# A change to a kernel

A Trainium2 kernel in raw Bass. Each change is traced through the code before it is run; then its result is given, and at the end why.

## The inputs

From the reference program:

~~~python
kernel_name = 'mk_seq_postln_d2_jaxref_r8_f2ff0c'
~~~

The reference program's inputs, by name, type and shape:

~~~text
L0_attn_x: float32 [2, 1024, 128]
L0_attn_Wq: float32 [128, 128]
L0_attn_bq: float32 [128]
L0_attn_Wk: float32 [128, 128]
L0_attn_bk: float32 [128]
L0_attn_Wv: float32 [128, 128]
L0_attn_bv: float32 [128]
L0_attn_Wo: float32 [128, 128]
L0_attn_bo: float32 [128]
L0_ffn_Wr: float32 [128, 8]
L0_ffn_br: float32 [8]
L0_ffn_W1: float32 [8, 128, 256]
L0_ffn_b1: float32 [8, 256]
L0_ffn_W2: float32 [8, 256, 128]
L0_ffn_b2: float32 [8, 128]
L1_attn_q_a: float32 [16, 128, 64]
L1_attn_q_b: float32 [16, 64, 8]
L1_attn_k_a: float32 [16, 128, 64]
L1_attn_k_b: float32 [16, 64, 8]
L1_attn_v_w: float32 [128, 128]
L1_attn_v_b: float32 [128]
L1_attn_o_w: float32 [128, 128]
L1_attn_o_b: float32 [128]
L1_ffn_q_w: float32 [128, 128]
L1_ffn_q_b: float32 [128]
L1_ffn_k_w: float32 [128, 64]
L1_ffn_k_b: float32 [64]
L1_ffn_v_w: float32 [128, 64]
L1_ffn_v_b: float32 [64]
L1_ffn_o_w: float32 [128, 128]
L1_ffn_o_b: float32 [128]
L1_ffn_router_w: float32 [128, 8]
L1_ffn_router_b: float32 [8]
L1_ffn_w1: float32 [8, 128, 256]
L1_ffn_b1: float32 [8, 256]
L1_ffn_w2: float32 [8, 256, 128]
L1_ffn_b2: float32 [8, 128]
~~~

## The kernel

This version passes the check below. Parts that the changes do not touch are left out, as marked.

~~~python
from contextlib import ExitStack
import concourse.bass as bass
from concourse import mybir
ALU = mybir.AluOpType
ACT = mybir.ActivationFunctionType
AX = mybir.AxisListType
F32 = mybir.dt.float32
BF16 = mybir.dt.bfloat16
U32 = mybir.dt.uint32
I32 = mybir.dt.int32
P = 128
B, S, D = 2, 1024, 128
T = B * S
NT = T // P
TB = S // P
H = 16
NH = B * H
E = 8
F = 2 * D
FB = F // P
CH = 512
NCH = T // CH
TPC = CH // P
CB = NCH // B
UNITS = NCH * E
# ... lines 26 to 30 left out
FOURS = [range(h, h + 4) for h in range(0, H, 4)]
# ... lines 32 to 36 left out
class Attention:
    def __init__(self, layer, head_dim, scale_dim, causal):
        self.layer = layer
        self.hd = head_dim
        self.width = H * head_dim
# ... lines 42 to 45 left out
        self.causal = causal
        if causal:
# ... lines 48 to 60 left out
                [(1, 0), (2, 0), (3, 0), (4, 0), (0, 0), (4, 1), (0, 1), (0, 2), (0, 3)],
                [(6, 0), (8, 0), (7, 0), (8, 1), (5, 1), (5, 0), (7, 1), (5, 2), (5, 3)]]
            self.adds = 3
        else:
            self.by_query = [[(i, 4 * c, 4)] for i in range(TB) for c in range(2)]
            self.maxima = 2
            self.by_key = [[(j, 4 * half, 4, 2 * half + j % 2)] for two in range(0, TB, 2) for half in range(2)
                           for j in range(two, two + 2)]
            self.masked = ()
            self.batches = [range(c, c + 4) for c in range(0, 16, 4)]
            self.pv_order = [[(c, 0) for c in batch] for batch in self.batches]
            self.adds = 1
        self.chunks = len(self.by_key)
    def query_diagonal(self, c):
        return self.causal and c < 2
ATTENTIONS = [Attention(0, 8, 8, True), Attention(1, 8, 8, True), Attention(2, 4, 4, False)]
class Head:
    def __init__(self, g):
        self.g = g
        self.a = ATTENTIONS[g // NH]
        self.n = g % NH
        self.b, self.h = self.n // H, self.n % H
        self.slot = g % RING
        self.first_of_group = self.n % self.a.group == 0
# ... lines 85 to 97 stand in the diff
            self.query_rows = slice(64 * half, 64 * half + QUERY_ROWS)
            self.key_rows = slice(64 * half, 64 * half + 64)
            self.max_row = 64 * half + QUERY_ROWS
    def batch_of(self, c):
        return next(k for k, batch in enumerate(self.a.batches) if c in batch)
    def probs_place(self, c):
        return c if self.a.causal else c % 8
HEADS = [Head(g) for g in range(3 * NH)]
RUNS = (range(0, NH), range(NH, 3 * NH))
CHUNKS = [sum(hd.a.chunks for hd in HEADS[:g]) for g in range(3 * NH + 1)]
BATCHES = [sum(len(hd.a.batches) for hd in HEADS[:g]) for g in range(3 * NH + 1)]
GROUP = [sum(hd.ends_group for hd in HEADS[:g]) for g in range(3 * NH + 1)]
GROUPS = [[hd for hd in HEADS if GROUP[hd.g] == i] for i in range(GROUP[-1])]
ADDS = [sum(heads[0].a.adds for heads in GROUPS[:i]) for i in range(len(GROUPS) + 1)]
def pv_before(g, c):
    if not HEADS[g].a.causal and c >= 8:
        return BATCHES[g] + (c - 8) // 4 + 1
    if g == 0:
        return 0
    if HEADS[g - 1].a.causal:
        return BATCHES[g - 1] + HEADS[g - 1].batch_of(c) + 1
    return BATCHES[g - 1] + (c + 8) // 4 + 1
def queries_upto(run, g, c):
    if g + AHEAD >= run.stop:
        return CHUNKS[run.stop]
    there, here = HEADS[g + AHEAD].a.chunks, HEADS[g].a.chunks
# ... lines 124 to 127 left out
def at_head(g, k):
    return (0, g, k) if g < NH else (2, g, k)
def at_unit(f, m, half):
    return (1 + 2 * f, m, half)
PLACES = ([at_head(g, k) for g in RUNS[0] for k in range(2)]
          + [at_unit(0, m, half) for m in range(UNITS) for half in range(2)]
          + [at_head(g, k) for g in RUNS[1] for k in range(len(HEADS[g].a.batches))]
# ... lines 135 to 140 left out
def put_attention_out(L, b, place, at=range(10)):
    c0, c1 = BY_SEQUENCE[b]
    k = 2 * L + 1
    at = [later(place, i) for i in at]
# ... lines 145 to 158 left out
def put_routing(f, b, place, at=range(9)):
# ... lines 160 to 172 left out
def item(L, c, w):
    return 2 * NCH + 2 * NCH * (L - 1) + 2 * c + w
def item_of(i):
    return 1 + (i - 2 * NCH) // (2 * NCH), i // 2 % NCH, i % 2
def put_stores(L, b, g, at_once, first=0):
    left = [("store", L, b, four, p) for four in range(first, len(FOURS)) for p in range(PARTS)]
    while left:
        n = at_once.pop(0) if at_once else 1
        put(at_head(g, 0), *left[:n])
# ... lines 182 to 191 left out
for c, g in enumerate((4, 6, 8, 10)):
    put(at_head(g, 1), ("bias", 0, c))
put_routing(0, 0, put_attention_out(0, 0, at_head(17, 1), (0, 1, 2, 4, 5, 7, 8, 10, 11, 12)),
# ... lines 195 to 205 left out
put_next_qkv(3, at_head(32, 0))
put(at_head(36, 1), ("bias", 1, 2))
put(at_head(37, 1), ("bias", 1, 3))
put_stores(1, 1, 38, [2, 1])
place = put_attention_out(1, 0, at_head(49, 1))
# ... lines 211 to 213 left out
place = put_attention_out(1, 1, at_head(65, 1), (0, 1, 4, 5, 7, 8, 10, 12, 13, 16))
# ... lines 215 to 217 left out
put_routing(1, 0, put_attention_out(2, 0, at_head(82, 1), (0, 1, 4, 5, 8)), (0, 1, 2, 4, 7, 8, 9, 12, 13))
# ... lines 219 to 225 left out
TAKEN = {step: i + 1 for i, step in enumerate(THROUGH_BANK)}
ROOTS = [step for place in PLACES for step in BETWEEN[place] if step[0] == "root"]
NORMS = [step for place in PLACES for step in BETWEEN[place] if step[0] == "norm"]
ROOT_OF = {(step[1], c): i + 1 for i, step in enumerate(ROOTS) for c in step[2]}
NORM_OF = {step[1:]: i + 1 for i, step in enumerate(NORMS)}
STATS = [step for place in PLACES for step in BETWEEN[place] if step[0] == "stats"]
STATS_OF = {step[1:]: i + 1 for i, step in enumerate(STATS)}
# ... lines 233 to 235 left out
BIAS_OF = {step[1:]: i + 1 for i, step in enumerate(BIASES)}
assert [step[1] for step in THIRDS] == list(range(2 * NCH, 6 * NCH))
def build(nc, inp, out):
    ctx = ExitStack()
    with ctx:
        def sb(name, shape, dt=F32):
            return ctx.enter_context(nc.sbuf_tensor(name, shape, dt))
        sems = {}
        def sem(name):
            if name not in sems:
                sems[name] = ctx.enter_context(nc.semaphore(name))
            return sems[name]
        qk_dram = [nc.dram_tensor(f"qk_parts_{a.layer}", (B, 2, a.width, PARTS * PARTS, S), BF16, kind="Internal").ap()
                   for a in ATTENTIONS]
        x = sb("x", [P, NT, D])
        xT = sb("xT", [P, T])
        x_plus = sb("x_plus", [P, NT, D])
        acc = sb("acc", [P, NT, D])
# ... lines 254 to 259 left out
        sums = sb("sums", [P, 2, CH])
# ... lines 261 to 269 left out
        a_tok = sb("a_tok", [P, NT, D])
# ... lines 271 to 287 left out
        ident = sb("ident", [P, P])
        ident16 = sb("ident16", [P, P], BF16)
        mask16 = sb("mask16", [P, 4, P], BF16)
        w_sb = {n: sb("sb_" + n, list(ap.shape)) for n, (ap, _) in inp.items()
                if n not in ("x", "q_aT", "k_aT", "k_b")}
        w_sb["q_aT"] = acc[0:RANK]
        w_sb["k_aT"] = acc[RANK:P]
        w_sb["k_b"] = sb("sb_k_b", [P, H, D // H])[RANK:P]
        w_eff = [sb("wq_eff", [P, D]), sb("wk_eff", [P, D])]
        bank = [ctx.enter_context(nc.psum_tensor(f"bank{i}", [P, CH], F32)) for i in range(8)]
        S1 = [bank[0], bank[1], bank[6]]
        S2 = [bank[2], bank[3], bank[5]]
        SUM = bank[4]
        Y = [bank[5], bank[6]]
        SHARED = bank[7]
        FIRST = [bank[2], bank[3], bank[6], bank[7]]
# ... lines 304 to 314 left out
        def pieces(n):
            into, of = w_sb[n][:], inp[n][0]
            if len(of.shape) < 3 or of.shape[1] * of.shape[2] <= P or n in groups["low_rank"]:
# ... lines 318 to 320 left out
        def loaded(eng, g):
            eng.wait_ge(sem(f"loaded_{g}"), 16 * sum(len(pieces(n)) for n in groups[g]))
# ... lines 323 to 329 left out
        def qkv_weights(a):
            if a.layer == 0:
                return w_sb["wqT0"][:], w_sb["wkT0"][:], w_sb["wvT0"][:], w_sb["bv0"], w_sb["bq0"], w_sb["bk0"]
            if a.layer == 1:
                return w_eff[0][:], w_eff[1][:], w_sb["wvT1"][:], w_sb["bv1"], None, None
            return w_sb["wq2"][:], w_sb["wk2"][:], w_sb["wv2"][:], w_sb["bv2"], w_sb["bq2"], w_sb["bk2"]
# ... lines 336 to 344 left out
        def at_place_before(run, g, k):
            here = at_head(g, k)
            return None if here == at_head(run.start, 0) else later(here, -1)
# ... lines 348 to 352 left out
        def _(sp):
# ... lines 354 to 357 left out
            def store_part(L, b, four, p):
                a = ATTENTIONS[L]
                of_heads = slice(a.hd * FOURS[four][0], a.hd * (FOURS[four][-1] + 1))
                for w in range(2):
# ... lines 362 to 366 left out
                    if L > 0 and four == 0 and p == 0:
                        sp.wait_ge(sem("part3"), item(L, BY_SEQUENCE[b][-1], w) + 1 - 2 * NCH)
# ... lines 369 to 373 left out
            def load_head(g):
                hd = HEADS[g]
# ... lines 376 to 378 left out
                if a.causal:
# ... lines 380 to 385 left out
                for i, into in enumerate(hd.data_rows):
# ... lines 387 to 389 left out
            def load_max(g):
                hd = HEADS[g]
# ... lines 392 to 394 left out
            def between(place):
                for kind, *which in BETWEEN[place]:
                    if kind == "store":
                        store_part(*which)
            def head(run, g):
                hd = HEADS[g]
# ... lines 401 to 404 left out
                for k in range(len(hd.a.batches)):
                    between(at_head(g, k))
# ... lines 407 to 415 left out
            for piece in load("low_rank") + load("out0"):
# ... lines 417 to 445 left out
            for c in range(NCH):
# ... lines 447 to 449 left out
            sp.wait_ge(sem("stored"), 16 * NCH)
        @block.gpsimd
        def _(pool):
# ... lines 453 to 461 left out
            nc.gpsimd.memset(ident[:], 0.0).then_inc(sem("identity"), 1)
            pool.wait_ge(sem("identity"), 1)
            nc.gpsimd.affine_select(out=ident[:], in_=ident[:], compare_op=ALU.not_equal, fill=1.0, base=0,
# ... lines 465 to 489 left out
            def between(place):
                for kind, *which in BETWEEN[place]:
                    if kind == "bias":
                        L, c = which
                        if L == 0:
                            loaded(pool, "out0")
                            pool.wait_ge(sem(f"loaded_x{c}"), 16)
                        else:
                            loaded(pool, "attn1")
                            pool.wait_ge(sem("normed"), NORM_OF[(2, c)])
                        nc.gpsimd.tensor_tensor(x_plus[:, tiles(c), :], x[:, tiles(c), :],
                                                w_sb[f"bo{L}"][:].unsqueeze(1).to_broadcast([P, TPC, D]), ALU.add
                                                ).then_inc(sem("biased"), 1)
                    if kind == "third":
                        L, c, w = item_of(which[0])
                        third(which[0], L, w, tokens(c)).then_inc(sem("part3"), 1)
                    if kind == "root":
                        k, chunks = which
                        group = slice(TPC * chunks[0], TPC * (chunks[-1] + 1))
                        pool.wait_ge(sem("var"), STATS_OF[(k, chunks[-1])])
                        link(nc.gpsimd.tensor_scalar(rstd[:, group], mean_var[:, group, 1], LN_EPS, None, ALU.add))
                        link(nc.gpsimd.tensor_tensor(rstd[:, group], rstd[:, group], minus_half[:, group], ALU.pow))
                        link(nc.gpsimd.tensor_tensor(shift[:, group], mean_var[:, group, 0], rstd[:, group], ALU.mult))
                        nc.gpsimd.tensor_scalar(shift[:, group], shift[:, group], -1.0, None, ALU.mult
                                                ).then_inc(sem("rstd"), 1)
                    if kind == "route_gate":
                        route_gate(*which)
# ... lines 517 to 522 left out
            def take_v(g):
                hd = HEADS[g]
                a = hd.a
                ge(pool, "pv", BATCHES[max(g - RING + 1, 0)])
                if a.layer == 0 and hd.n == 0:
                    pool.wait_ge(sem("v_first"), NCH)
# ... lines 529 to 547 left out
            def add_quarters(i):
# ... lines 549 to 552 left out
                if not a.causal:
# ... lines 554 to 563 left out
            def mask(g, which):
                c = HEADS[g].a.masked[which]
                p = probs[:, HEADS[g].probs_place(c), :].rearrange("p (t q) -> p t q", q=P)
# ... lines 567 to 569 left out
            def head(run, g):
                hd = HEADS[g]
                if hd.a.causal:
# ... lines 573 to 575 left out
                for k in range(len(hd.a.batches)):
                    if k == 1 and g > run.start and HEADS[g - 1].ends_group:
                        add_quarters(GROUP[g - 1])
                    if k == 1 and hd.a.causal:
                        mask(g, 1)
                    before = at_place_before(run, g, k)
                    if before is not None:
                        between(before)
                if g + AHEAD < run.stop:
                    split_max(g + AHEAD)
            for m, (b, w, c) in enumerate(items_first):
                if w == 1:
                    third(m, 0, w, tokens(CB * b + c)).then_inc(sem("third_k"), 1)
            for f, run in enumerate(RUNS):
# ... lines 590 to 596 left out
                for m in range(UNITS):
                    for half in range(2):
                        between(at_unit(f, m, half))
        @block.scalar
        def _(act):
            def transposed_first(chunks):
                for c in chunks:
                    act.wait_ge(sem("xT_ps"), c + 1)
                    nc.scalar.activation(xT[:, tokens(c)], bank[c % 2][:], ACT.Copy).then_inc(sem("xT_first"), 1)
            def second(i, L, w, t):
# ... lines 607 to 610 left out
                    taken(act, "qk", i)
                nc.scalar.activation(parts[w][0:wd, 1, t], rest[0:wd, i % 4, :], ACT.Copy).then_inc(sem("part2"), 1)
            def bias_of(L, w):
                bias = qkv_weights(ATTENTIONS[L])[4 + w]
                return {} if bias is None else {"bias": bias[0:ATTENTIONS[L].width, :]}
            def part1_first(m):
                b, w, c = items_first[m]
                act.wait_ge(sem("qk_ps"), m + 1)
                nc.scalar.activation(parts[w][:, 0, tokens(CB * b + c)], FIRST[m % 4][:], ACT.Identity, **bias_of(0, w)
                                     ).then_inc(sem("part1"), 1)
            def second_first(m):
                b, w, c = items_first[m]
                second(m, 0, w, tokens(CB * b + c))
            def qkv_first():
                for b in range(B):
                    transposed_first(BY_SEQUENCE[b])
                    if b == 0:
                        loaded(act, "bias0")
                    m = 4 * b
                    part1_first(m)
                    part1_first(m + 1)
                    second_first(m)
                    part1_first(m + 2)
                    second_first(m + 1)
# ... lines 635 to 643 stand in the diff
                    if kind == "aT":
                        L, c = which
                        full(act, step)
                        nc.scalar.activation(aT[0:ATTENTIONS[L].width, tokens(c)], SHARED[0:ATTENTIONS[L].width, :],
                                             ACT.Copy).then_inc(sem("taken"), 1)
                    if kind == "mla":
                        full(act, step)
                        nc.scalar.activation(xT[:, tokens(which[1])], SHARED[:], ACT.Identity,
                                             bias=w_sb["bo2"][:, 0:1]).then_inc(sem("taken"), 1)
                    if kind == "norm":
                        k, c = which
                        act.wait_ge(sem("rstd"), ROOT_OF[(k, c)])
                        for t in range(TPC * c, TPC * (c + 1)):
                            ins = nc.scalar.activation(x[:, t, :], x_plus[:, t, :], ACT.Identity,
                                                       bias=shift[:, t:t + 1], scale=rstd[:, t:t + 1])
                        ins.then_inc(sem("normed"), 1)
                    if kind == "xT":
                        full(act, step)
                        nc.scalar.activation(xT[:, tokens(which[1])], SHARED[:], ACT.Copy).then_inc(sem("taken"), 1)
                    if kind == "gateT":
                        full(act, step)
                        nc.scalar.activation(gateT[:, tokens(which[1])], SHARED[0:E, :], ACT.Copy
                                             ).then_inc(sem("taken"), 1)
                    if kind == "gb":
                        full(act, step)
                        nc.scalar.activation(acc[:, tiles(which[1]), :],
                                             SHARED[:].rearrange("p (t d) -> p t d", d=D), ACT.Copy
                                             ).then_inc(sem("taken"), 1)
                    if kind == "qk":
                        L, c, w = item_of(which[0])
                        wd = ATTENTIONS[L].width
                        loaded(act, f"attn{L}")
# ... lines 676 to 688 left out
                        nc.scalar.activation(into, into, ACT.Exp).then_inc(sem("route_exp"), 1)
            def rows(g):
                act.wait_ge(sem("neg_ps"), g + 1)
                ge(act, f"max_in{g % RING}", 16 * (g // RING))
                nc.scalar.activation(neg_rows[:, g % RING, :], neg_ps, ACT.Copy).then_inc(sem("neg_rows"), 1)
            def take_sums(i):
                act.wait_ge(sem("pv"), BATCHES[GROUPS[i][-1].g + 1])
                ge(act, "out", i - 1)
                nc.scalar.activation(sums[:, i % 2, :], SUM[:], ACT.Copy).then_inc(sem("sums"), 1)
            def take_out(i):
                a = GROUPS[i][0].a
                act.wait_ge(sem("out"), i + 1)
                ge(act, "total", ADDS[max(i - 1, 0)])
                nc.scalar.activation(by_quarter[:, i % 2, :, :, 0:a.group * a.dv],
                                     SHARED[:].rearrange("p (t g c) -> p t g c", t=4, g=4)[:, :, :, 0:a.group * a.dv],
                                     ACT.Copy).then_inc(sem("by_quarter"), 1)
            def head(run, g):
                hd = HEADS[g]
                group_done = g > run.start and HEADS[g - 1].ends_group
                for k, batch in enumerate(hd.a.batches):
                    for c in batch:
                        i = CHUNKS[g] + c
                        act.wait_ge(sem("scores_k"), i + 1)
                        ge(act, "pv", pv_before(g, c))
# ... lines 713 to 719 stand in the diff
                    if k == 0 and group_done:
                        take_sums(GROUP[g - 1])
                    if k == 1 and group_done:
                        take_out(GROUP[g - 1])
            def experts(f, last):
                def hid(m):
                    at = UNITS * f + m
                    act.wait_ge(sem("hid_ps"), at + 1)
                    if m >= 2:
                        act.wait_ge(sem("y_ps"), at - 1)
                    for fb in range(FB):
                        e = m % E
                        nc.scalar.activation(hidden[:, m % 2, fb, :], bank[2 * (m % 2) + fb][:],
                                             ACT.Relu if f == 0 else ACT.Gelu,
                                             bias=w_sb[f"b1_{f}"][:, FB * e + fb:FB * e + fb + 1]
                                             ).then_inc(sem("hid"), 1)
                loaded(act, f"ffn{f}")
                take_sums(last)
                hid(0)
                take_out(last)
                for m in range(UNITS):
                    if m + 1 < UNITS:
                        hid(m + 1)
                    between(at_unit(f, m, 0))
                    between(at_unit(f, m, 1))
            act.wait_ge(sem("identity"), 2)
            nc.scalar.activation(sums[:, 0, 0:1], ident[:, 0:1], ACT.Copy).then_inc(sem("table"), 1)
# ... lines 747 to 752 stand in the diff
        @block.vector
        def _(dve):
            linked = [0]
            def link(ins):
                linked[0] += 1
                ins.then_inc(sem("vector_chain"), 1)
                dve.wait_ge(sem("vector_chain"), linked[0])
            def v_out(a, c, ps):
                bv = qkv_weights(a)[3]
                for t in range(TPC):
                    tile = TPC * c + t
                    ins = nc.vector.tensor_tensor(
                        v_of(a)[:, H * (tile // TB):H * (tile // TB + 1), tile % TB, 1:a.dv],
                        ps[:, P * t:P * t + a.width].rearrange("p (h d) -> p h d", h=H),
                        bv[:].rearrange("p (h d) -> p h d", h=H), ALU.add)
                return ins
            def second_rest(i, L, w, t, ps):
                wd = ATTENTIONS[L].width
                bias = qkv_weights(ATTENTIONS[L])[4 + w]
                dve.wait_ge(sem("part1"), i + 1)
                if L > 0:
                    ge(dve, "part3", i - 3 - 2 * NCH)
                elif i >= 4:
                    dve.wait_ge(sem(("third_q", "third_k")[w]), i % 2 + 1)
                if bias is None:
# ... lines 778 to 780 left out
            def qkv_first():
# ... lines 782 to 790 left out
                for b in range(B):
# ... lines 792 to 798 left out
                    for cv in BY_SEQUENCE[b]:
                        dve.wait_ge(sem("v_ps"), cv + 1)
                        v_out(ATTENTIONS[0], cv, bank[4 + cv % 2]).then_inc(sem("v_first"), 1)
            def find_max(i):
                g, c = query_chunk(i)
                hd = HEADS[g]
# ... lines 805 to 812 left out
                else:
                    at = 0
                    for t, first, count in a.by_query[c]:
                        which = (1 if a.causal else 0) + first // 4
                        ins = nc.vector.tensor_reduce(tile_max[:, hd.slot, t, which:which + 1],
                                                      s1[:, at:at + P * count], AX.X, ALU.max)
                        at += P * count
                ins.then_inc(sem("max_taken"), 1)
                if c == a.chunks - 1:
                    dve.wait_ge(sem("max_taken"), CHUNKS[g + 1])
                    ge(dve, "neg_parts", 4 * (g - RING + 1))
                    nc.vector.tensor_reduce(neg_max[:, hd.slot, :], tile_max[:, hd.slot, :, 0:a.maxima], AX.X, ALU.max,
                                            negate=True).then_inc(sem("neg_max"), 1)
            def normalise(i):
                first = GROUPS[i][0]
                a, G, h = first.a, first.a.group, first.h
                o = total[:, i % 2, :, 0:G * a.dv].rearrange("p t (g d) -> p t g d", g=G)
                dve.wait_ge(sem("total"), ADDS[i + 1])
                nc.vector.reciprocal(den_inv[:, i % 2, :, 0:G], o[:, :, :, 0]).then_inc(sem("normalised"), 1)
                dve.wait_ge(sem("normalised"), 2 * i + 1)
                nc.vector.tensor_tensor(
                    a_tok[:, of_sequence(first.b), a.hd * h:a.hd * (h + G)].rearrange("p t (g d) -> p t g d", g=G),
                    o[:, :, :, 1:a.dv], den_inv[:, i % 2, :, 0:G].unsqueeze(3).to_broadcast([P, TB, G, a.hd]),
                    ALU.mult).then_inc(sem("normalised"), 1)
            def head(run, g, found):
                hd = HEADS[g]
                for k, batch in enumerate(hd.a.batches):
                    for c in batch:
                        upto = queries_upto(run, g, c)
                        for i in range(found, upto):
# ... lines 843 to 851 stand in the diff
                return found
            def layer_sum(k, c):
                t = tiles(c)
                f = k // 2 - 1
                dve.wait_ge(sem("y_taken"), UNITS * f + E * (c + 1))
                xt = x[:, t, :].rearrange("p t d -> p (t d)")
                xp = x_plus[:, t, :].rearrange("p t d -> p (t d)")
                if f == 0:
                    link(nc.vector.tensor_tensor(x_plus[:, t, :], x[:, t, :], acc[:, t, :], ALU.add))
                else:
                    link(nc.vector.scalar_tensor_tensor(xp, acc[:, t, :].rearrange("p t d -> p (t d)"), MIX, xt,
                                                        ALU.mult, ALU.add))
                    link(nc.vector.tensor_tensor(xp, xp, xt, ALU.add))
            def statistics(k, c):
                for t in range(TPC * c, TPC * (c + 1)):
                    ins = nc.vector.bn_stats(stats[:, t, :], x_plus[:, t, :])
                link(ins)
                for t in range(TPC * c, TPC * (c + 1)):
                    ins = nc.vector.bn_aggr(mean_var[:, t, :], stats[:, t, :])
                ins.then_inc(sem("var"), 1)
            def top_two(b):
                for t in range(TB * b, TB * (b + 1)):
                    ins = nc.vector.max(top[:, t, :], logits[:, t, :])
                link(ins)
# ... lines 876 to 878 left out
            def route_first(f, b):
                s = of_sequence(b)
                nc.vector.tensor_tensor(logits[:, s, :], SHARED[:, 0:TB * E].rearrange("p (t e) -> p t e", e=E),
                                        w_sb[f"br_{f}"][:].unsqueeze(1).to_broadcast([P, TB, E]), ALU.add
# ... lines 883 to 921 left out
            def between(place):
                for step in BETWEEN[place]:
                    kind, *which = step
                    if kind == "proj":
                        L, c = which
                        t = tiles(c)
                        dve.wait_ge(sem("biased"), BIAS_OF[(L, c)])
                        full(dve, step)
                        nc.vector.tensor_tensor(x_plus[:, t, :], SHARED[:].rearrange("p (t d) -> p t d", d=D),
                                                x_plus[:, t, :], ALU.add).then_inc(sem("taken"), 1)
                    if kind == "stats":
                        k, c = which
                        if k % 2 == 0:
                            layer_sum(k, c)
                        else:
                            taken(dve, "proj", k // 2, c)
                        statistics(k, c)
                    if kind == "logits":
                        f, b = which
                        loaded(dve, f"route{f}")
                        full(dve, step)
                        route_first(f, b)
                    if kind == "route_top":
                        route_top(*which)
                    if kind == "route_weights":
                        route_weights(*which)
                    if kind == "v":
                        L, c = which
                        loaded(dve, f"attn{L}")
                        full(dve, step)
                        v_out(ATTENTIONS[L], c, SHARED).then_inc(sem("taken"), 1)
# ... lines 953 to 957 left out
            def experts(f, last):
                for m in range(UNITS):
                    c, e = m // E, m % E
                    at = UNITS * f + m
                    between(at_unit(f, m, 0))
# ... lines 963 to 975 left out
                    between(at_unit(f, m, 1))
                    rests(at_unit(f, m, 1))
            nc.vector.memset(qk[:, :, 1, :], 1.0).then_inc(sem("ones"), 1)
            loaded(dve, "bias0")
            qkv_first()
            dve.wait_ge(sem("constants"), CONSTANTS)
            for f, run in enumerate(RUNS):
# ... lines 983 to 990 left out
        def _(pe):
            mm = nc.tensor.matmul
# ... lines 993 to 996 left out
            def transpose_first(chunks):
                for c in chunks:
# ... lines 999 to 1001 left out
                    for t in range(TPC):
                        ins = nc.tensor.transpose(bank[c % 2][:, P * t:P * (t + 1)], x[:, TPC * c + t, :], ident[:])
                    ins.then_inc(sem("xT_ps"), 1)
            def values(a, c, ps):
                wv = qkv_weights(a)[2]
                for t in range(TPC):
                    tile = TPC * c + t
                    ins = mm(ps[:, P * t:P * t + a.width], xT[:, P * tile:P * (tile + 1)], wv, start=True, stop=True)
                return ins
            def qkv_first():
                def transposed_upto(b):
                    pe.wait_ge(sem("xT_first"), (b + 1) * CB)
                def queries_and_keys(b):
                    for m in range(4 * b, 4 * b + 4):
                        _, w, c = items_first[m]
                        ge(pe, "rest", m - 3)
                        mm(FIRST[m % 4][:], qkv_weights(ATTENTIONS[0])[w], xT[:, tokens(CB * b + c)],
                           start=True, stop=True).then_inc(sem("qk_ps"), 1)
                def values_first(b):
                    for cv in BY_SEQUENCE[b]:
                        ge(pe, "v_first", cv - 1)
                        values(ATTENTIONS[0], cv, bank[4 + cv % 2]).then_inc(sem("v_ps"), 1)
                transpose_first(BY_SEQUENCE[0])
                transposed_upto(0)
                loaded(pe, "attn0")
                queries_and_keys(0)
                transpose_first(BY_SEQUENCE[1])
                values_first(0)
# ... lines 1030 to 1041 stand in the diff
                hd = HEADS[g]
                a = hd.a
                s1 = S1[i % len(S1)]
                if c == 0:
                    pe.wait_ge(sem(f"qk_in{hd.slot}"), qk_loaded(hd))
                ge(pe, "max_taken", i + 1 - len(S1))
                first = True
                if a.query_diagonal(c):
                    mm(s1[:], ident16[:], mask16[:].rearrange("p t k -> p (t k)"), start=True, stop=False,
                       skip_group_check=True)
                    first = False
                at = 0
                for t, k0, count in a.by_query[c]:
                    ins = mm(s1[:, at:at + P * count], qk[hd.query_rows, hd.place, 0, P * t:P * (t + 1)],
                             qk[hd.query_rows, hd.place, 1, P * k0:P * (k0 + count)], start=first, stop=True,
                             skip_group_check=not first)
                    at += P * count
                ins.then_inc(sem("scores_q"), 1)
            def scores_by_key(g, c):
                hd = HEADS[g]
                i = CHUNKS[g] + c
                s2 = S2[i % len(S2)]
                if c == 0:
                    pe.wait_ge(sem(f"max_in{hd.slot}"), 16 * (g // RING + 1))
                ge(pe, "probs", i + 1 - len(S2))
                at = 0
                for j, q0, count, _ in hd.a.by_key[c]:
                    ins = mm(s2[:, at:at + P * count], qk[hd.key_rows, hd.place, 1, P * j:P * (j + 1)],
                             qk[hd.key_rows, hd.place, 0, P * q0:P * (q0 + count)], start=True, stop=True)
                    at += P * count
                ins.then_inc(sem("scores_k"), 1)
            def max_rows(g):
                pe.wait_ge(sem("neg_parts"), 4 * (g + 1))
                move_in("neg_rows", g + 1)
                nc.tensor.transpose(neg_ps, neg_parts[:, g % RING].rearrange("p c t -> p (c t)"), ident16[:]
                                    ).then_inc(sem("neg_ps"), 1)
            def probs_by_v(g, k):
                hd = HEADS[g]
                a = hd.a
                order = [(c, b, a.by_key[c][b][1] // 4, a.by_key[c][b][3]) for batch in a.pv_order for c, b in batch]
# ... lines 1082 to 1087 stand in the diff
                pe.wait_ge(sem("probs"), CHUNKS[g] + a.batches[k][-1] + 1)
                for c, b in a.pv_order[k]:
                    if c in a.masked and (c, b) == next(y for y in a.pv_order[k] if y[0] == c):
                        pe.wait_ge(sem("masked"), 2 * g + a.masked.index(c) + 1)
                    j, q0, count, quarter = a.by_key[c][b]
                    at = P * sum(blk[2] for blk in a.by_key[c][:b])
                    half, q = q0 // 4, P * (q0 % 4)
                    this = (c, b, half, quarter)
                    ins = mm(SUM[Q * quarter:Q * (quarter + 1), q:q + P * count], v_head_of(a)[:, hd.slot, j, :],
                             probs[:, hd.probs_place(c), at:at + P * count],
                             start=this in opens and hd.first_of_group, stop=this in closes and hd.ends_group,
                             skip_group_check=True)
                ins.then_inc(sem("pv"), 1)
            def turn_sums(i):
                pe.wait_ge(sem("sums"), i + 1)
                move_in("by_quarter", i + 1)
                for t in range(4):
                    ins = nc.tensor.transpose(SHARED[:, P * t:P * (t + 1)], sums[:, i % 2, P * t:P * (t + 1)], ident[:])
                ins.then_inc(sem("out"), 1)
            def between(place):
                for step in BETWEEN[place]:
                    kind, *which = step
                    if step not in TAKEN:
                        continue
                    if kind == "aT":
                        L, c = which
                        a = ATTENTIONS[L]
                        groups_done = (L * NH + H * (c // CB + 1)) // a.group if L < 2 else (
                            GROUP[2 * NH] + H * (c // CB + 1) // a.group)
                        pe.wait_ge(sem("normalised"), 2 * groups_done)
                        move_in("taken", TAKEN[step])
                        for t in range(TPC):
                            ins = nc.tensor.transpose(SHARED[0:a.width, P * t:P * (t + 1)],
                                                      a_tok[:, TPC * c + t, 0:a.width], ident[:])
                    if kind == "proj":
                        L, c = which
                        if L == 0:
                            loaded(pe, "out0")
                        taken(pe, "aT", L, c)
                        move_in("taken", TAKEN[step])
                        for t in range(TPC):
                            tile = TPC * c + t
                            ins = mm(SHARED[:, P * t:P * (t + 1)], aT[:, P * tile:P * (tile + 1)], w_sb[f"woT{L}"][:],
                                     start=True, stop=True)
                    if kind == "mla":
# ... lines 1133 to 1135 left out
                        ins = mm(SHARED[:], w_sb["wo2"][:], aT[0:ATTENTIONS[L].width, tokens(c)], start=True, stop=True)
                    if kind == "xT":
# ... lines 1138 to 1140 left out
                        for t in range(TPC):
                            ins = nc.tensor.transpose(SHARED[:, P * t:P * (t + 1)], x[:, TPC * c + t, :], ident[:])
                    if kind == "logits":
                        f, b = which
                        loaded(pe, f"route{f}")
# ... lines 1146 to 1148 left out
                        for t in range(TB):
                            tile = TB * b + t
                            ins = mm(SHARED[:, E * t:E * (t + 1)], xT[:, P * tile:P * (tile + 1)], w_sb[f"wr_{f}"][:],
                                     start=True, stop=True)
                    if kind == "gateT":
# ... lines 1154 to 1156 left out
                        for t in range(TPC):
                            ins = nc.tensor.transpose(SHARED[0:E, P * t:P * (t + 1)], gate[:, TPC * c + t, :], ident[:])
                    if kind == "gb":
                        f, c = which
                        taken(pe, "gateT", f, c)
                        move_in("taken", TAKEN[step])
                        for t in range(TPC):
                            tile = TPC * c + t
                            ins = mm(SHARED[:, P * t:P * (t + 1)], gateT[:, P * tile:P * (tile + 1)],
                                     w_sb[f"b2_{f}"][:], start=True, stop=True)
                    if kind == "qk":
                        L, c, w = item_of(which[0])
                        a = ATTENTIONS[L]
                        loaded(pe, f"attn{L}")
                        taken(pe, "xT", L + 1, c)
                        move_in("taken", TAKEN[step])
                        ins = mm(SHARED[0:a.width, :], qkv_weights(a)[w], xT[:, tokens(c)], start=True, stop=True)
                    if kind == "v":
                        L, c = which
                        move_in("taken", TAKEN[step])
                        ins = values(ATTENTIONS[L], c, SHARED)
                    ins.then_inc(sem("shared_full"), 1)
            def head(run, g, asked):
                hd = HEADS[g]
                for k, batch in enumerate(hd.a.batches):
                    for c in batch:
                        upto = min(queries_upto(run, g, c) + 1, CHUNKS[run.stop])
                        for i in range(asked, upto):
                            scores_by_query(i)
# ... lines 1186 to 1192 stand in the diff
                    if k == 1 and g > run.start and HEADS[g - 1].ends_group:
                        turn_sums(GROUP[g - 1])
                    if k > 0:
# ... lines 1196 to 1203 stand in the diff
                    c, e = m // E, m % E
                    ge(pe, "hid", FB * (UNITS * f + m - 1))
                    for fb in range(FB):
                        ins = mm(bank[2 * (m % 2) + fb][:], w_sb[f"w1_{f}"][:, e, P * fb:P * (fb + 1)],
                                 xT[:, tokens(c)], start=True, stop=True)
                    ins.then_inc(sem("hid_ps"), 1)
                def down(m):
                    e = m % E
                    at = UNITS * f + m
                    ge(pe, "y_taken", at - 1)
                    pe.wait_ge(sem("hid"), FB * (at + 1))
                    for t in range(TPC):
                        for fb in range(FB):
                            ins = mm(Y[m % 2][:, P * t:P * (t + 1)], hidden[:, m % 2, fb, P * t:P * (t + 1)],
                                     w_sb[f"w2_{f}"][:, e, fb, :], start=fb == 0, stop=fb == FB - 1)
                    ins.then_inc(sem("y_ps"), 1)
                loaded(pe, f"ffn{f}")
                pe.wait_ge(sem("max_taken"), CHUNKS[RUNS[f].stop])
                up(0)
                turn_sums(last)
                for m in range(UNITS):
                    if m + 1 < UNITS:
                        up(m + 1)
                    between(at_unit(f, m, 0))
# ... lines 1228 to 1236 stand in the diff
                half_way = CHUNKS[run.start + 1] + HEADS[run.start].a.chunks // 2
# ... lines 1238 to 1246 stand in the diff
                last = run.stop - 1
                probs_by_v(last, len(HEADS[last].a.batches) - 1)
                experts(f, GROUP[last])
CONSTANTS = 13
def kernel(**inputs):
    import numpy as np
    import concourse.bacc as bacc
    from concourse import mybir as _mybir
    from concourse.bass_utils import run_bass_kernel_spmd
    g = {n: np.asarray(v) for n, v in inputs.items()}
    f32 = np.float32
    nc = bacc.Bacc("TRN2", target_bir_lowering=False, num_devices=1)
    arrays, inp = {}, {}
    def give(name, a, group):
        a = np.ascontiguousarray(a)
        arrays["in_" + name] = a
        inp[name] = (nc.dram_tensor("in_" + name, a.shape, _mybir.dt.from_np(a.dtype), kind="ExternalInput").ap(), group)
    def over_tokens(row):
        return np.broadcast_to(row.reshape(1, -1), (P, row.size))
    give("x", g["L0_attn_x"].reshape(T, D), "x")
    give("wqT0", g["L0_attn_Wq"].T, "attn0")
    give("wkT0", g["L0_attn_Wk"].T, "attn0")
    give("wvT0", g["L0_attn_Wv"].T, "attn0")
    give("woT0", g["L0_attn_Wo"].T, "attn0")
    give("bq0", g["L0_attn_bq"].reshape(D, 1), "attn0")
    give("bk0", g["L0_attn_bk"].reshape(D, 1), "attn0")
    give("bv0", over_tokens(g["L0_attn_bv"]), "attn0")
    give("bo0", over_tokens(g["L0_attn_bo"]), "attn0")
    give("q_aT", g["L1_attn_q_a"].transpose(2, 0, 1), "low_rank")
    give("q_b", g["L1_attn_q_b"].transpose(1, 0, 2), "low_rank")
    give("k_aT", g["L1_attn_k_a"].transpose(2, 0, 1), "low_rank")
    give("k_b", g["L1_attn_k_b"].transpose(1, 0, 2), "low_rank")
    def experts(f, wr, br, w1, b1, w2, b2):
# ... lines 1280 to 1283 left out
        give(f"w2_{f}", g[w2].reshape(E, FB, P, D).transpose(2, 0, 1, 3), f"ffn{f}")
# ... lines 1285 to 1290 left out
    lat = D // 2
    kph = lat // H
    give("wq2", g["L1_ffn_q_w"].reshape(D, H, D // H)[:, :, :kph].reshape(D, lat), "attn2")
# ... lines 1294 to 1296 left out
    give("bq2", g["L1_ffn_q_b"].reshape(H, D // H)[:, :kph].reshape(lat, 1), "attn2")
    give("bk2", g["L1_ffn_k_b"].reshape(lat, 1), "attn2")
    give("bv2", over_tokens(g["L1_ffn_v_b"]), "attn2")
    give("bo2", g["L1_ffn_o_b"].reshape(D, 1), "attn2")
    experts(1, "L1_ffn_router_w", "L1_ffn_router_b", "L1_ffn_w1", "L1_ffn_b1", "L1_ffn_w2", "L1_ffn_b2")
    out = nc.dram_tensor("out_x", (T, D), F32, kind="ExternalOutput").ap()
    build(nc, inp, out)
    r = run_bass_kernel_spmd(nc, [arrays], core_ids=[0])
    return r.results[0]["out_x"].reshape(B, S, D)
~~~

## The check

Each version is built for the chip and then run in the instruction-level simulator with its race detector on. The run must end, and the outputs must be finite and agree with the reference within bounds. A version can fail by a data race, a semaphore race, a deadlock, NaN or inf, wrong values, a read of memory that it has not written, or a refusal by the build. The simulator fills memory that was never written with NaN and refuses most reads of bytes that still belong to an earlier tile.

## Change 1, to the kernel above

~~~diff
--- before.py
+++ after.py
@@ -85,13 +85,11 @@
         self.ends_group = self.n % self.a.group == self.a.group - 1
         if self.a.causal:
             self.place = g % RING
-            self.read_after = 1
             self.data_rows = [slice(0, 36), slice(64, 100)]
             self.query_rows = slice(0, P // 2 + QUERY_ROWS)
             self.key_rows = slice(0, P)
             self.max_row = P // 2 + QUERY_ROWS
         else:
-            self.read_after = 2
             half = self.n // 2 % 2
             self.place = self.n % 2 + 2 * (self.n // 4 % 2)
             self.data_rows = [slice(64 * half, 64 * half + 36)]
@@ -635,9 +633,10 @@
                     part1_first(m + 3)
                     second_first(m + 2)
                     second_first(m + 3)
+            def effective_weights():
+                act.wait_ge(sem("eff_ps"), 1)
                 for w in range(2):
-                    act.wait_ge(sem("eff_ps"), w + 1)
-                    nc.scalar.activation(w_eff[w][:], bank[w][:, 0:D], ACT.Copy).then_inc(sem("eff"), 1)
+                    nc.scalar.activation(w_eff[w][:], SUM[:, D * w:D * (w + 1)], ACT.Copy).then_inc(sem("eff"), 1)
             def between(place):
                 for step in BETWEEN[place]:
                     kind, *which = step
@@ -713,7 +712,7 @@
                         nc.scalar.activation(probs[:, hd.probs_place(c), :], S2[i % len(S2)][:], ACT.Exp,
                                              scale=hd.a.scale).then_inc(sem("probs"), 1)
                         before = at_place_before(run, g, k)
-                        if c == batch[hd.read_after] and before is not None:
+                        if c == batch[2] and before is not None:
                             between(before)
                     if k == 0 and g + 1 < run.stop:
                         rows(g + 1)
@@ -747,6 +746,8 @@
             qkv_first()
             for f, run in enumerate(RUNS):
                 rows(run.start)
+                if f == 0:
+                    effective_weights()
                 for g in run:
                     head(run, g)
                 experts(f, GROUP[run.stop - 1])
@@ -843,9 +844,9 @@
                             find_max(i)
                         found = upto
                         before = at_place_before(run, g, k)
-                        if c == batch[hd.read_after] and before is not None:
+                        if c == batch[2] and before is not None:
                             between(before)
-                        if c == batch[hd.read_after + 1] and before is not None:
+                        if c == batch[3] and before is not None:
                             rests(before)
                     if k == 0 and g - 2 >= run.start and HEADS[g - 2].ends_group:
                         normalise(GROUP[g - 2])
@@ -1030,12 +1031,15 @@
                 transposed_upto(1)
                 queries_and_keys(1)
                 values_first(1)
-            def effective_weights():
-                loaded(pe, "low_rank")
-                for w, (a_n, b_n) in enumerate((("q_aT", "q_b"), ("k_aT", "k_b"))):
-                    for h in range(H):
-                        ins = mm(bank[w][:, 8 * h:8 * h + 8], w_sb[a_n][:, h, :], w_sb[b_n][:, h, :],
-                                 start=True, stop=True)
+            def effective_weight(i):
+                w, h = i // H, i % H
+                if i == 0:
+                    loaded(pe, "low_rank")
+                    pe.wait_ge(sem("v_first"), NCH)
+                a_n, b_n = (("q_aT", "q_b"), ("k_aT", "k_b"))[w]
+                ins = mm(SUM[:, D * w + 8 * h:D * w + 8 * h + 8], w_sb[a_n][:, h, :], w_sb[b_n][:, h, :],
+                         start=True, stop=True)
+                if i == 2 * H - 1:
                     ins.then_inc(sem("eff_ps"), 1)
             def scores_by_query(i):
                 g, c = query_chunk(i)
@@ -1082,6 +1086,8 @@
                 opens = {next(m for m in order if m[2:] == hq) for hq in {m[2:] for m in order}}
                 closes = {next(m for m in reversed(order) if m[2:] == hq) for hq in {m[2:] for m in order}}
                 if k == 0:
+                    if g == 0:
+                        pe.wait_ge(sem("eff"), 2)
                     pe.wait_ge(sem("v_head"), g + 1)
                     if hd.first_of_group:
                         ge(pe, "sums", GROUP[g])
@@ -1186,7 +1192,7 @@
                         asked = upto
                         scores_by_key(g, c)
                         before = at_place_before(run, g, k)
-                        if c == batch[1] and before is not None and not HEADS[before[1]].a.causal:
+                        if c == batch[1] and before is not None:
                             between(before)
                     if k == 0 and g + 1 < run.stop:
                         max_rows(g + 1)
@@ -1196,8 +1202,6 @@
                         probs_by_v(g, k - 1)
                     elif g > run.start:
                         probs_by_v(g - 1, len(HEADS[g - 1].a.batches) - 1)
-                    if hd.a.causal:
-                        between(at_head(g, k))
                 return asked
             def experts(f, last):
                 def up(m):
@@ -1228,9 +1232,9 @@
                     down(m)
                     between(at_unit(f, m, 1))
             pe.wait_ge(sem("identity"), 2)
+            for _ in range(5):
+                mm(SUM[:, 0:P], ident[:], ident[:], start=True, stop=True)
             qkv_first()
-            effective_weights()
-            pe.wait_ge(sem("eff"), 2)
             pe.wait_ge(sem("constants"), CONSTANTS)
             for f, run in enumerate(RUNS):
                 ge(pe, "y_taken", UNITS * f)
@@ -1238,9 +1242,14 @@
                 asked = CHUNKS[run.start]
                 for i in range(asked, half_way):
                     scores_by_query(i)
+                    if f == 0:
+                        effective_weight(i)
                 max_rows(run.start)
                 for i in range(half_way, CHUNKS[run.start + AHEAD] + 1):
                     scores_by_query(i)
+                    if f == 0:
+                        for product in range(half_way + 4 * (i - half_way), min(half_way + 4 * (i - half_way + 1), 2 * H)):
+                            effective_weight(product)
                 asked = CHUNKS[run.start + AHEAD] + 1
                 for g in run:
                     asked = head(run, g, asked)
~~~

### Trace

**Step 1. Hunks in order.**
- `read_after` is removed from both head kinds.
- Act: `effective_weights` becomes a function. It waits `eff_ps` >= 1 and copies `SUM[:, D*w:D*(w+1)]` (bank 4) into `w_eff[w]`. Formerly it read banks 0 and 1.
- Act `head`: `between(before)` runs at `batch[2]` for all heads; causal heads used `batch[1]`.
- Act main: `effective_weights()` is called after `rows(0)`.
- DVE `head`: `between` at `batch[2]`, `rests` at `batch[3]`.
- PE: `effective_weight(i)` is one product of 32, into SUM, with a `v_first` >= 4 wait at i=0 and an `eff_ps` increment at i=31.
- PE `probs_by_v`: at g=0, k=0 it waits `eff` >= 2.
- PE `head`: `between(before)` at `batch[1]` for every head; the causal `between(at_head(g, k))` at the end is gone.
- PE main: five matmuls into `SUM[:, 0:P]`; the `eff` >= 2 wait before the scores is gone; products are interleaved with the first scores.

**Step 2. Are the indices of the causal batches in range?** `pv_order` lists chunks 0 to 4 and then 5 to 8, so there are 9 chunks. The printed orders fit batches of 5 and 4, although the `batches` line itself is left out. `batch[3]` exists in both, being chunks 3 and 8. Non-causal batches have 4 and keep their old indices 2 and 3.

**Step 3. Are all 32 products issued exactly once?** `half_way` = 9 + 9//2 = 13. The first loop gives products 0 to 12. In the second loop i=13 gives 13..16, i=14 gives 17..20, i=15 gives 21..24, i=16 gives 25..28, i=17 gives 29..31, and i=18 gives `range(33, 32)`, which is empty. `AHEAD` is left out; with 2 the loop ends at 18, and a larger value only adds empty ranges. A value of 1 would make the old second loop empty, `range(13, 10)`, so its form points to 2 or more. Product 31 makes the one increment that Act waits for.

**Step 4. The warm-up matmuls.** `ident` is complete after `identity` >= 2, waited just above. The five writes go to bank 4 before `qkv_first`, whose `values` for cv=0 rewrite it from the same PE queue. The Trainium skill says matmuls start and complete in program order. No engine reads bank 4 until `v_ps` >= 1. Operands are SBUF, output PSUM, 128 columns, closed groups.

**Step 5. Does product 0 overwrite bank 4 while DVE reads it?** cv=0 and cv=2 use bank 4. DVE increments `v_first` after each `v_out`, and product 0 waits `pe.wait_ge(sem("v_first"), NCH)` with NCH=4, so cv=2 and cv=3 have both been read. Closed by that line.

**Step 6. What else did the removed `eff` wait protect?** Act reached its old copies after all of `qkv_first`, so that wait also covered banks 0, 1, 2, 3, 6 and 7.
- Scores i=0 and i=1 use banks 0 and 1. Act's reads there are counted by `xT_first`, and `transposed_upto(1)` waits 4.
- Scores i=2 write bank 6, last used by m=6 (`FIRST[2]`), read by Act (`part1`) and DVE (`second_rest`). `ge(pe, "max_taken", 0)` gives no cover. Product 0 is issued after scores 0, however, so the `v_first` >= 4 wait stands ahead of scores 2. In DVE's loop the `cv` block ends each b, so its fourth increment follows the remainder work of sequence 1, if that sits in the left-out lines before it. `second_rest` waits `part1` >= i+1, hence Act's reads are past as well.
- Banks 2, 3, 5 and 7 are first reused later on the same PE queue, so the same wait covers them.

The new wait takes over the role of the old one.

**Step 7. Do the products disturb each other in SUM?** Product i writes columns `D*w + 8*h` to +8. i=0 covers 0..7, i=15 covers 120..127, i=16 covers 128..135, i=31 covers 248..255. Each has start=True, which clears bits of the bank but not data, and nothing accumulates, so all 256 columns keep their values. Act's slices 0..127 and 128..255 match.

**Step 8. Row tiles in one bank.** `q_aT` is `acc[0:RANK]` and `k_aT` is `acc[RANK:P]`. If RANK is 64 (its line is left out), w=0 uses the upper row tile and w=1 the lower. Formerly these went to banks 0 and 1; now both go to bank 4. At i=13 products 15 and 16 are adjacent with no score between them. The Trainium skill's PSUM page says different row tiles may not access one bank at the same time, and reports collisions on silicon at four or more columns. Here there are 8. This is a real exposure on the chip. PE's own queue order is the only order between the two, and whether the simulator overlaps row tiles, or its detector flags two PE writes in queue order, is not shown. It stays open as the chief risk.

**Step 9. Act's read of SUM against the next PE write.** Act waits `eff_ps` >= 1, attached to the last product. PE next touches SUM in `probs_by_v(0, 0)`, called from head 0 at k=1, after `eff` >= 2. Both copies are therefore complete. `w_eff` is read by layer 1 `qk` steps far later on PE, after that wait. `acc` still holds the low-rank operands until then; the printed Act write to it is `gb`, which follows on Act's queue.

**Step 10. Can the start deadlock?** Act stops after `rows(0)` for `eff_ps`. PE needs `neg_parts` (Pool) for `max_rows(0)` and `max_taken` (DVE) for scores up to 18. The scores PE issued before head 0 are the same as before, when Act equally stood blocked on `scores_k`. PE reaches product 31 without needing Act's head 0. No cycle in the printed waits.

**Step 11. The moved PE `between`.** The old PE order on SHARED was `between(g-1,1)`, `max_rows(g+1)`, `between(g,0)`, `turn_sums`, `between(g,1)`. The new order at head g is `between(g-1,1)` at chunk 1, `max_rows(g+1)`, then at k=1 `between(g,0)` at chunk 6, then `turn_sums`. The sequence is identical, so the `move_in` chain, whose body is left out, meets the same predecessors.

Takers: PE fills at `batch[1]`, then issues the scores of `batch[2]`; Act takes at `batch[2]`, DVE at `batch[2]` or, in `rests`, at `batch[3]`. The fill precedes the take and needs nothing from that same take. An `aT` in place (g,0) waits `normalised`, which DVE gives at the end of k=0, before PE's chunk 6 depends on it.

At head 64, `before` is (63,1), formerly done by the causal tail, so nothing is run twice or lost. A middle head such as 17 has the same pattern.

**Step 12. The last place of run 0, (31,1).** PE formerly ran it and now never does. The printed Act and DVE code reaches a head place only as `before` of a later batch of the same run, and (31,1) has none, so a SHARED step there had no taker even earlier; the place should carry none.

**Step 13. Weighing.** Coverage, bank reuse, semaphores and SHARED order all close on printed lines. The riskiest new access is the write of SUM by products of two row tiles, ordered by PE queue order alone; for the readers it is closed by `eff_ps` and `eff` >= 2. If a fault appears first, a bank conflict at products 15 and 16 is the likeliest. The forecast is a pass.

Verdict before the run: it passes the check (chance of passing: 75 in 100).

### Result

The version failed with a data race.

~~~text
PsumBankConflict: PSUM bank conflict (core 0): PE WRITE(bank4) and the earlier PE WRITE(bank4) both use PSUM bank 4, partitions 0-31, and nothing orders them: the earlier instruction is PE instruction #96 and engine PE is only synchronized with PE instructions through #85. PSUM collision: two Tensor Engine matmuls from different row tiles (stationary operands at SBUF partitions 0 and 64, tiling mode 64x128) write the same PSUM bank quadrant (partitions 0-127 and 0-127) without ordering. The PE array runs different row tiles of one tiling mode concurrently; on trn2 this is NRT error 1004 (PSUM_COLLISION) at 4 or more fp32 columns per matmul and silently wrong sums at 1-2 columns.
Prior Instruction I-10777 :  PE Matmult out=[dt.float32@bank4_set+120:[[512, 128], [1, 8]]] in=[dt.float32@sb_q_b_set+120:[[128, 64], [1, 8]], dt.float32@acc_set+1920:[[2048, 64], [1, 128]]] start_tensor_calc=True stop_tensor_calc=True tile_size=(64, 128) tile_position=(0, 0) 
Current Instruction I-10778 :  PE Matmult out=[dt.float32@bank4_set+128:[[512, 128], [1, 8]]] in=[dt.float32@sb_k_b_set+8192:[[128, 64], [1, 8]], dt.float32@acc_set+131072:[[2048, 64], [1, 128]]] start_tensor_calc=True stop_tensor_calc=True tile_size=(64, 128) tile_position=(64, 0) 
~~~

## Trying a fix

Step 8 found this. PE #96, I-10777 at `bank4_set+120`, is product 15; I-10778 at `+128` is product 16. Their row tiles (0, 0) and (64, 0) need a completion wait between them. Counting both halves on `eff_ps` supplies it, with Act waiting for 2.

~~~diff
--- before.py
+++ after.py
@@ -635,5 +635,5 @@
                     second_first(m + 3)
             def effective_weights():
-                act.wait_ge(sem("eff_ps"), 1)
+                act.wait_ge(sem("eff_ps"), 2)
                 for w in range(2):
                     nc.scalar.activation(w_eff[w][:], SUM[:, D * w:D * (w + 1)], ACT.Copy).then_inc(sem("eff"), 1)
@@ -1037,8 +1037,10 @@
                     loaded(pe, "low_rank")
                     pe.wait_ge(sem("v_first"), NCH)
+                if i == H:
+                    pe.wait_ge(sem("eff_ps"), 1)
                 a_n, b_n = (("q_aT", "q_b"), ("k_aT", "k_b"))[w]
                 ins = mm(SUM[:, D * w + 8 * h:D * w + 8 * h + 8], w_sb[a_n][:, h, :], w_sb[b_n][:, h, :],
                          start=True, stop=True)
-                if i == 2 * H - 1:
+                if i % H == H - 1:
                     ins.then_inc(sem("eff_ps"), 1)
             def scores_by_query(i):
~~~

Products 15 and 31 each add one to `eff_ps`. Product 16 waits for 1, so every product of the upper row tile is complete before the lower one writes bank 4. Act waits for 2, hence for product 31. The new wait needs only an earlier PE instruction, so it adds no cycle, and the second increment follows the wait for the first. The remaining risk is a second fault hidden behind this one, in the moved SHARED steps or left-out lines. Chance of passing: 84 in 100.

The patched version passed the check.

The pass confirms that a completion wait between products 15 and 16 removes the conflict, and that nothing it hid fails the check; the patched version was not run on a chip. The patch cures the fault and keeps the products in SUM among the first scores. It gives up the overlap of the two row tiles at that one point. The moved `between` calls and the warm-up matmuls passed only together with the rest.

## Why change 1 failed

The Trainium skill's PSUM page decides the case: different row tiles may not access one bank at the same time, and software has to order them. Disjoint columns do not help, since the rule goes by the bank and its quadrants.

Before the change the old code kept the two halves in `bank[w]`, two different banks, so the same neighbouring products needed no wait.

A chip would be harmed: the message and the skill page both give error 1004 at 4 or more fp32 columns, and these products have 8.

The trace in hindsight. Step 8 found the place, the two products, the bank, the column count and the page's rule, then left it open; Step 13 forecast a pass with 75. It left open whether "PE's own queue order" might be enough for the checker. The PSUM page it cited already refuses that order for the chip: it says software must ensure synchronization between row tiles, and reports the collision as measured. Between `mm(SUM[:, D * w + 8 * h:` at i=15 and i=16 the failing version has no wait, since those in `effective_weight` sit under `if i == 0:`. The stationary operands start at partitions 0 and `RANK`; the line that sets `RANK` is left out, and the message gives 64, the value that Step 8 assumed. On that value, the missing wait was enough to forecast a failure.

Step 13 is wrong that coverage, bank reuse, semaphores and SHARED order "all close on printed lines". The reuse of bank 4 by product 16 is not closed at all, and Steps 3, 6 and 11 themselves rest in part on left-out lines.

Step 4 rightly used the statement that matmuls complete in program order, because its warm-up matmuls take the whole of `ident` as stationary operand; the statement does not order the row tiles of products 15 and 16. Step 7 is right about the values, but columns are not the unit of a collision.

Step 12 agrees with the printed code, since `experts` calls `between` only for unit places; that (31,1) carries no step is an inference, because the plan lines are partly left out.

To carry over. When matmuls that used separate PSUM banks are moved into one, compare the start partitions of their stationary operands; if they fall in different row tiles of one tiling mode and the outputs share a bank quadrant, look for a completion wait or an explicit drain between them, because PE queue order and disjoint columns do not suffice.
